# A change to a kernel

A Trainium2 kernel in raw Bass. Each change is traced through the code before it is run; then its result is given, and at the end why.

## The inputs

The reference program's inputs, by name, type and shape:

~~~text
x: float32 [32, 32, 512]
cond_512: float32 [32, 64]
L0_cond_weights: float32 [4, 32, 32, 3]
L0_cond_biases: float32 [4, 32]
L0_cond_mod_w: float32 [4, 32, 64]
L0_cond_mod_b: float32 [4, 32]
L0_attn_w_qkv: float32 [1536, 512]
L0_attn_b_qkv: float32 [1536]
L0_attn_w_out: float32 [512, 512]
L0_attn_b_out: float32 [512]
L0_cond2_weights: float32 [4, 32, 32, 3]
L0_cond2_biases: float32 [4, 32]
L0_cond2_mod_w: float32 [4, 32, 64]
L0_cond2_mod_b: float32 [4, 32]
L0_ffn_gate: float32 [8, 16]
L0_ffn_kernel: float32 [512, 512]
L0_ffn_bias: float32 [512]
L0_ffn_lora_A: float32 [16, 32, 512]
L0_ffn_lora_B: float32 [16, 512, 32]
L0_ffn_lora_A_shared: float32 [32, 512]
L0_ffn_lora_B_shared: float32 [512, 32]
~~~

## The kernel

This version passes the check below. Parts that the changes do not touch are left out, as marked.

~~~python
from contextlib import ExitStack
import numpy as np
import concourse.bass as bass
from concourse import mybir
F32 = mybir.dt.float32
F32R = mybir.dt.float32r
ALU = mybir.AluOpType
ACT = mybir.ActivationFunctionType
AX_X = mybir.AxisListType.X
B, C, L = 32, 32, 512
STYLE = 64
TAPS, PH = 3, 4
M = L // PH
MP = M + 2
G, GB = 8, 4
HG = G // 2
NL = 4
TILE_B = (5, 4, 7, 6)
HEADS, HD = 32, 16
NT = L // 128
NQKV = 3 * NT
LORAS, RANK = 16, 32
# ... lines 23 to 25 left out
BLUR = [0.125, 0.375, 0.375, 0.125]
# ... lines 27 to 29 left out
C_SEL = C_MASK + 8
# ... lines 31 to 35 left out
S_T, S_MB, N_S = NL * PH * C, NL * PH * C + B, NL * PH * C + B + NL
def shape_constants():
# ... lines 38 to 40 left out
    for h in range(HEADS):
        bias = slopes[h] * (k - (C - 1)).astype(np.float32)
# ... lines 43 to 45 left out
    out[:, C_SEL:C_SEL + C] = np.tile(np.eye(C), (4, 1))
    return out
def pack_chain(w, b, mw, mb, style):
# ... lines 49 to 51 left out
    out[:, W_T:W_T + TAPS * NL * C] = np.tile(wt.reshape(C, -1), (PH, 1))
    out[:, W_UP:W_UP + TAPS * C] = np.tile(w[1].transpose(0, 2, 1).reshape(C, -1), (PH, 1))
    for at, l, phases in ((W_T1, 0, range(PH)), (W_T3, 2, range(PH)), (W_T3B, 2, TILE_B)):
        for i, p in enumerate(phases):
            for j, s in enumerate(phases):
                if abs(p - s) <= 1:
                    out[C * i:C * i + C, at + C * j:at + C * j + C] = w[l, :, :, p - s + 1].T
    out[:, W_CB:W_CB + NL] = np.tile(b.T, (PH, 1))
    out[:, W_B4:W_B4 + C] = b[3][None, :]
# ... lines 61 to 64 left out
def build(nc, x, xph, chain_w, chain_s, w_qkvT, bqk_d, b_qkv, w_outT, b_out, gates, ffn_w, ffn_b,
          lora_a, lora_bT, lora_asT, lora_bsT, consts, out):
    ctx = ExitStack()
    with ctx:
        def sb(name, shape, dtype=F32):
            return ctx.enter_context(nc.sbuf_tensor(name, shape, dtype))
        def sb_at(name, offset, shape, dtype=F32):
            return nc.alloc_sbuf_tensor_at(name, shape, dtype, offset=offset), offset + 4 * int(np.prod(shape[1:]))
        def sem(name):
            return ctx.enter_context(nc.semaphore(name))
        acc = ctx.enter_context(nc.psum_tensor("acc", [128, BANKS, 512], F32))
# ... lines 76 to 83 stand in the diff
        ct_at = nc.sbuf_base
        cT = sb("cT", [128, HG, PH, 128])
        cL, _ = sb_at("cL", ct_at, [128, HG, PH, 128], F32R)
        cH = sb("cH", [128, HG, PH, 128], F32R)
        qT = sb("qT", [128, NT, 2, 128])
        kT = sb("kT", [128, NT, 2, 128])
        km = sb("km", [128, NT, 8, 128])
        v2 = sb("v2", [128, 2, 2, L])
        S = sb("S", [128, 2, HEADS * C])
        pblk = sb("pblk", [128, 2, 16, 128])
        stat = sb("stat", [128, 2, 2, HEADS])
        oT = sb("oT", [128, 2, NT * 128])
        w_at = nc.sbuf_base
        wqkvT = sb("wqkvT", [128, PH, NQKV * 128])
        wL, _ = sb_at("wL", w_at, [128, PH, NQKV * 128], F32R)
        wh_at = nc.sbuf_base
# ... lines 100 to 109 stand in the diff
        cbr, b4row = chw[:, W_CB:W_B4], chw[:, W_B4:N_W]
# ... lines 111 to 117 stand in the diff
        sin = sb("sin", [128, G])
        tabA = sb("tabA", [128, 3, B])
        tabB = sb("tabB", [128, 3, B])
        edge = sb("edge", [128, B])
        scale32 = sb("scale32", [32, 128])
        d4row = sb("d4row", [128, B, C])
        gsm = sb("gsm", [128, NT, G])
        kmf = km[:, :, :, :].rearrange("p a b c -> p (a b c)")
        la_nat = kmf[:, 0:2048].rearrange("p (t l) -> p t l", t=4)
        lbT = kmf[:, 2048:4096].rearrange("p (t l) -> p t l", t=4)
        gmat = qT[:, :, :, :].rearrange("p a b c -> p (a b c)").rearrange("p (t g r) -> p t g r", t=4, g=G)
        kff, _ = sb_at("kff", w_at, [128, PH, L])
        kL, at = sb_at("kL", w_at, [128, PH, L], F32R)
        kH, at = sb_at("kH", at, [128, PH, L], F32R)
        aT, at = sb_at("aT", wh_at, [128, PH, G + 1, RANK])
        bT4, at = sb_at("bT4", at, [128, 2, L])
        bT, at = sb_at("bT", at, [64, 2, L])
        axT, at = sb_at("axT", at, [64, 2, 128])
        c2H, at = sb_at("c2H", at, [128, 2, PH * 128], F32R)
        c2L, at = sb_at("c2L", at, [128, 2, PH * 128], F32R)
        assert at <= wh_at + 4 * PH * NQKV * 128
        inside = z3[:, 0, :, :, 1:1 + M]
# ... lines 140 to 142 left out
        w2sum = z2[0:32, 0, 0, :, 1:1 + M].rearrange("p l (a i) -> p l a i", a=PH)
        w2sq, w2one = z2[0:32, 0, 1, 0:TAPS, 1:1 + M], z2[0:32, 0, 1, TAPS, 1:1 + M]
        d4diag = z2[0:32, 1, :, :, 1:1 + M]
        yout = xs[:, :, :, :].rearrange("p n s m -> p n (s m)")
        scratch = nc.dram_tensor("scratch", (G, 128, PH, M), F32, kind="Internal").ap()
        acc_ready = sem("acc_ready")
        const_in, x_in = sem("const_in"), [sem(f"x_in{i}") for i in range(G)]
        chs_in, chw_in = [sem(f"chs_in{i}") for i in range(2)], [sem(f"chw_in{i}") for i in range(2)]
        wide_in, wqkv_in, wo_in, kff_in, lora_in, gate_in = (
            sem(n) for n in ("wide_in", "wqkv_in", "wo_in", "kff_in", "lora_in", "gate_in"))
# ... lines 153 to 161 stand in the diff
        scored, added, pv_half, cleared = sem("scored"), sem("added"), sem("pv_half"), sem("cleared")
        km_ready = [sem(f"km_ready{t}") for t in range(NT)]
        shifted, exp_done, pblk_ready = sem("shifted"), sem("exp_done"), sem("pblk_ready")
        oT_ready, x1_ready, xf_ready = sem("oT_ready"), sem("x1_ready"), sem("xf_ready")
        ax_ready, bt_ready, y_ready = sem("ax_ready"), sem("bt_ready"), sem("y_ready")
        y_out = [sem(f"y_out{i}") for i in range(2)]
        dve_done, act_done, pool_done = sem("dve_done"), sem("act_done"), sem("pool_done")
        style_ready, sq_ready, var_read, diag_ready = (sem(n) for n in ("style_ready", "sq_ready", "var_read", "diag_ready"))
        sqrt_ready = sem("sqrt_ready")
# ... lines 171 to 176 stand in the diff
            for name in names.split():
# ... lines 178 to 189 stand in the diff
                       "Y.2 L2.7 L4.4 Y.3 L4.5 AX.4 L3.6 Y.4 AX.5 Y.5 L4.6 L4.7 AX.6 AX.7 Y.6 Y.7")
        banks_of = {"PA": 1, "PB": 1, "PC": 2, "L1": 2, "L2": 2, "L3": 4, "L4": 1, "LORA": 1, "QK": 4, "V": 1, "SC": 2, "PV": 1,
                    "OUT": 1, "AX": 1, "Y": 1}
        first_use, n = {}, 0
        for step in order:
            first_use[step] = n
            n += banks_of[step[0]]
        exp_after, norm_after, turn_after = {}, {}, {}
        for g in range(G):
            at = order.index(("SC", 0, g))
            exp_after[at + 1] = g
            later = at + {4: 5}.get(g, 4 - g % 2)
            norm_after[later] = g
            turn_after[max(later, order.index(("PV", 0, g - 1)) if g else 0)] = g
        assert len(exp_after) == len(norm_after) == len(turn_after) == G
        def bank(step, i=0):
            return acc[:, (first_use[step] + i) % BANKS, :]
        def take(pe, step, i=0):
            u = first_use[step] + i
# ... lines 209 to 211 left out
            return bank(step, i)
        def filled(eng, step, i=0):
            eng.wait_ge(acc_ready, first_use[step] + i + 1)
            return bank(step, i)
        def nth(c, g):
# ... lines 217 to 222 stand in the diff
                "PA": lambda: [(style_ready, c + 1)],
                "PB": lambda: [(var_read, c + 1)],
                "PC": lambda: [(d4_ready, c + 1), (d4_ready, c + 1)],
                "L1": lambda: [(z1_ready, nth(c, g)), (z1_ready, nth(c, g + 1))],
                "L2": lambda: [(z2_ready[i], nth(c, g)) for i in range(2)],
                "L3": lambda: [(z3_ready[i % 2], nth(c, g + i // 2)) for i in range(4)],
                "L4": lambda: [(ct_ready, nth(c, g))],
                "LORA": lambda: [(lprep, g + 2)],
                "QK": lambda: [(k_ready, g + 1), (k_ready, g + 2), (q_ready, g + 1), (q_ready, g + 2)],
                "V": lambda: [(v_ready, g + 1)],
                "SC": lambda: [(scored, 2 * g + 1), (scored, 2 * g + 2)],
                "PV": lambda: [(oT_ready, g + 1)],
                "OUT": lambda: [(added, g + 1)],
                "AX": lambda: [(ax_ready, g + 1)],
                "Y": lambda: [(y_ready, g + 1)],
            }[kind]()
        released = [r for step in order for r in readers(step)]
        assert len(released) == n
# ... lines 241 to 287 stand in the diff
            for i in range(2):
                sp.wait_ge(y_out[i], 16 * (G // 2))
        @block.tensor
        def _(pe):
            mm = nc.tensor.matmul
            def project_style(step, c):
                a = take(pe, step)
                pe.wait_ge(chs_in[c], 16)
                for l in range(NL):
                    last = mm(a[:, B * l:B * l + B], mwT[:, l, :], styT, start=True, stop=True)
                last.then_inc(acc_ready, 1)
            def sum_squares(step, c):
                a = take(pe, step)
                pe.wait_ge(sq_ready, c + 1)
                for l in range(NL):
                    last = mm(a[:, B * l:B * l + B], w2sum[:, l].rearrange("p a b -> p (a b)"), sq[:, l, :],
                              start=True, stop=True)
                last.then_inc(acc_ready, 1)
            def demod_rows(step, c):
# ... lines 307 to 309 left out
                for i in range(2):
                    a = take(pe, step, i)
                    mm(a, scale32[:, :], d4diag[:, i],
                       start=True, stop=True).then_inc(acc_ready, 1)
            def layer1(step, c, g):
                a = [take(pe, step, 0), take(pe, step, 1)]
                for i in range(2):
# ... lines 317 to 329 stand in the diff
                after(0)
                before(1).then_inc(acc_ready, 2)
# ... lines 332 to 344 stand in the diff
                    a.append((take(pe, step, 2 * i), take(pe, step, 2 * i + 1)))
                    z.append((z2[:, 0, (g + i) % 2], z2[:, 1, (g + i) % 2]))
                    pe.wait_ge(z2_fixed, nth(c, g + i))
                    mm(a[i][0], t3, z[i][0][:, :, 1:1 + M], start=True, stop=False, skip_group_check=True)
                    mm(a[i][1], t3b, z[i][1][:, :, 1:1 + M], start=True, stop=False, skip_group_check=True)
                def edge_product(i, tile, src, dst, tap, shift):
                    return mm(a[i][tile][dst:dst + 32, :], wT[src:src + 32, tap, 2, :],
                              z[i][1 - tile][src:src + 32, :, shift:shift + M], start=False, stop=shift == 1,
                              tile_position=(src, dst), skip_group_check=True)
# ... lines 354 to 368 left out
                before_4(0).then_inc(acc_ready, 4)
            def layer4(step, c, g):
                a = take(pe, step)
                pe.wait_ge(halo_ready, nth(c, g))
# ... lines 373 to 376 left out
                last.then_inc(acc_ready, 1)
            def lora(step, i):
# ... lines 379 to 392 left out
                last.then_inc(acc_ready, 1)
# ... lines 394 to 402 left out
            def keys_queries(step, g):
# ... lines 404 to 406 left out
                at = g % HG
                tokens = [z[:, at:at + 2].rearrange("p g s n -> p s g n") for z in (cH, cL)]
                for i in range(4):
# ... lines 410 to 414 left out
                    last.then_inc(acc_ready, 1)
            def values_of_tokens(step, g):
                a = take(pe, step)
                split_products(a, (wH[:, :, 2 * L:3 * L], wL[:, :, 2 * L:3 * L]),
                               (cH[:, g % HG], cL[:, g % HG])).then_inc(acc_ready, 1)
            def scores(step, g):
                a = [take(pe, step, 0), take(pe, step, 1)]
                pe.wait_ge(q_ready, g - g % 2 + 2)
                for t in range(NT):
# ... lines 424 to 428 left out
                    if t % 2:
                        last.then_inc(acc_ready, 1)
            def values(step, g):
                a = take(pe, step)
                for r2 in range(2):
                    pe.wait_ge(pblk_ready, 2 * g + r2 + 1)
                    for t in (2 * r2, 2 * r2 + 1):
                        for e in range(2):
                            for j in range(4):
                                col = (8 * t + 2 * j) * HD
                                last = mm(a[32 * j:32 * j + 32, 128 * t:128 * t + 128], v2[:, g % 2, e, col:col + 32],
                                          pblk[:, r2, 8 * (t % 2) + 2 * j + e, :], start=e == 0, stop=e == 1,
                                          tile_position=(0, 32 * j))
                    if r2 == 0:
                        last.then_inc(pv_half, 1)
                last.then_inc(acc_ready, 1)
            def output(step, g):
# ... lines 446 to 451 left out
                last.then_inc(acc_ready, 1)
            def low_rank(step, g):
# ... lines 454 to 456 left out
                pe.wait_ge(ct_ready, nth(1, g))
                for s in range(PH):
                    for i, gi in enumerate((g, G)):
                        last = mm(a[32 * i:32 * i + 32, 0:128], aT[:, s, gi, :], cT[:, g % HG, s, :], start=s == 0, stop=s == 3,
                                  tile_position=(0, 32 * i))
                last.then_inc(acc_ready, 1)
            def feed_forward(step, g):
# ... lines 464 to 471 left out
                split_products(a, (kH, kL), parts, first=False).then_inc(acc_ready, 1)
            for step in order:
# ... lines 474 to 495 left out
                elif kind == "LORA":
                    lora(step, g)
                elif kind == "QK":
                    keys_queries(step, g)
                elif kind == "V":
                    values_of_tokens(step, g)
                elif kind == "SC":
                    scores(step, g)
                elif kind == "PV":
                    values(step, g)
                elif kind == "OUT":
                    output(step, g)
                elif kind == "AX":
                    low_rank(step, g)
                else:
# ... lines 511 to 529 stand in the diff
                if kind == "PB":
                    act.wait_ge(var_read, c + 1)
                    nc.scalar.activation(dv[:, 1].rearrange("p a b -> p (a b)"), dv[:, 0].rearrange("p a b -> p (a b)"),
                                         ACT.Sqrt).then_inc(sqrt_ready, 1)
                elif kind == "L1":
# ... lines 535 to 537 left out
                elif kind == "L2":
                    for i in range(1 if by_dve(c, g) else 2):
                        scaled(z2[:, i, g % 2], step, i, c, g, 1).then_inc(z2_ready[i], 1)
                elif kind == "L3":
                    for i in (0, 2) if by_dve(c, g) else range(4):
                        scaled(z3[:, i % 2, (g + i // 2) % 2], step, i, c, g + i // 2, 2).then_inc(z3_ready[i % 2], 1)
                elif kind == "PV":
                    a = filled(act, step)
                    nc.scalar.activation(oT[:, g % 2, :], a, ACT.Copy).then_inc(oT_ready, 1)
                elif kind == "AX":
                    a = filled(act, step)
                    nc.scalar.activation(axT[0:64, g % 2, :], a[0:64, 0:128], ACT.Copy).then_inc(ax_ready, 1)
                    if g >= 2:
                        act.wait_ge(acc_ready, first_use[("Y", 1, g - 2)] + 1)
# ... lines 552 to 558 left out
        def _(pool):
            tt = nc.gpsimd.tensor_tensor
            steps = [0]
            def after(ins):
                steps[0] += 1
                ins.then_inc(pool_done, 1)
                pool.wait_ge(pool_done, steps[0])
            def masked_keys(g):
                mask = const[:, C_MASK:C_MASK + 8].unsqueeze(2).broadcast_to((128, 8, 128))
                if g >= 1:
                    pool.wait_ge(acc_ready, first_use[("SC", 0, g - 1)] + 2)
                for t in range(NT):
                    pool.wait_ge(k_ready, g - g % 2 + t // 2 + 1)
# ... lines 572 to 579 stand in the diff
            last.then_inc(zeros, 1)
            pool.wait_ge(zeros, 1)
            nc.gpsimd.memset(t2[:, :, :, :], 0.0)
            nc.gpsimd.memset(t4[:, :, :, :], 0.0)
            nc.gpsimd.memset(scale32[:, :], SCALE).then_inc(zeros, 1)
            pool.wait_ge(zeros, 2)
            nc.gpsimd.memset(pblk[:, :, :, :].rearrange("p a b c -> p (a b c)"), 0.0).then_inc(cleared, 1)
            pool.wait_ge(cleared, 1)
            for step in order:
# ... lines 589 to 607 stand in the diff
                    pool.wait_ge(taps_ready, 2 * c + 2)
                    for p in range(PH):
                        q = slice(32 * p, 32 * p + 32)
                        for i, n in enumerate((p, TILE_B[p], p + 8 if p < 2 else TILE_B[p] - 8)):
# ... lines 612 to 615 left out
                            if (p, i) < (PH - 1, 2):
                                after(tile)
# ... lines 618 to 622 left out
                elif kind == "L2":
                    pool.wait_ge(z2_ready[0], nth(c, g))
                    pool.wait_ge(z2_ready[1], nth(c, g))
                    at = slice(GB * g, GB * g + GB)
                    first, last = z2[0:32, 0, g % 2, :, 1], z2[64:96, 1, g % 2, :, M]
                    after(tt(first, first, edge[0:32, at], ALU.subtract))
                    tt(last, last, edge[64:96, at], ALU.subtract).then_inc(z2_fixed, 1)
                    pool.wait_ge(z2_fixed, nth(c, g))
                elif kind == "L3":
                    for g in (g, g + 1):
                        if nth(c, g) > 2:
                            before = nth(c, g) - 3
                            pool.wait_ge(acc_ready, first_use[("L4", before // G, before % G)] + 1)
                        pool.wait_ge(z3_ready[0], nth(c, g))
                        pool.wait_ge(z3_ready[1], nth(c, g))
                        after(nc.gpsimd.tensor_copy(halo[0:64, g % 2], z3[0:64, 0, g % 2, :, 2:2 + M]))
                        nc.gpsimd.tensor_copy(halo[64:128, g % 2], z3[64:128, 1, g % 2, :, 0:M]).then_inc(halo_ready, 1)
                        pool.wait_ge(halo_ready, nth(c, g))
                elif kind == "QK":
# ... lines 642 to 648 stand in the diff
        @block.vector
        def _(dve):
            v = nc.vector
            tt, stt, ts, copy = v.tensor_tensor, v.scalar_tensor_tensor, v.tensor_scalar, v.tensor_copy
            links = [0]
            def link(ins):
                links[0] += 1
# ... lines 656 to 663 stand in the diff
                    dve.wait_ge(xs_out[g % 2], 16 * (g // 2))
                ts(xs[:, g % 2], xres[:, g, :].rearrange("p (m s) -> p s m", s=PH), sin[:, g:g + 1], None,
                   ALU.mult).then_inc(xs_ready, 1)
            def style_scales(step, c):
                if c == 0:
                    square_sums(c)
                a = filled(dve, step)
                tt(stab2[:, c], a[:, 0:NL * B].rearrange("p (l b) -> p l b", l=NL),
                   mbr.unsqueeze(2).broadcast_to((128, NL, B)), ALU.add).then_inc(style_ready, 1)
                dve.wait_ge(style_ready, c + 1)
                if c == 0:
                    tt(sq[:, :, :], stab2[0:32, 0], stab2[0:32, 0], ALU.mult).then_inc(sq_ready, 1)
                    scale_first(0)
                else:
                    for j in range(GB):
                        last = copy(sin[32 * j:32 * j + 32, :], stab2[32 * j:32 * j + 32, 1, 0, :].rearrange("p (g j) -> p j g", j=GB)[:, j, :])
                    link(last)
            def square_sums(c):
                dve.wait_ge(chw_in[c], 16)
                taps = wT[0:32].rearrange("p k l o -> p k (l o)")
                link(tt(w2sq, taps, taps, ALU.mult))
                link(v.tensor_reduce(w2one, w2sq.rearrange("p k n -> p n k"), AX_X, ALU.add))
                copy(w2sum[:, :, :, :], w2one.rearrange("p (l o) -> p l o", l=NL).unsqueeze(2).broadcast_to((32, NL, PH, C)))
            def tables(step, c):
                stab = stab2[:, c]
# ... lines 689 to 698 stand in the diff
                dve.wait_ge(var_read, c + 1)
                d = dd[:, :, :].rearrange("p a b -> p (a b)")
                if c == 0:
                    scale_first(1)
                dve.wait_ge(sqrt_ready, c + 1)
                link(v.reciprocal(flat[1], flat[1]))
                link(tt(flat[2], flat[1], flat[1], ALU.mult))
                link(tt(flat[2], flat[2], flat[0], ALU.mult))
                link(ts(flat[2], flat[2], -0.5, 1.5, ALU.mult, ALU.add))
                link(tt(d, flat[1], flat[2], ALU.mult))
                b = [cbr[:, l:l + 1] for l in range(NL)]
                stt(tabA[:, 0, :], dd[:, 0, :], SCALE, dd[:, 1, :], ALU.mult, ALU.mult)
                ts(tabB[:, 0, :], dd[:, 1, :], b[0], None, ALU.mult)
                stt(tabA[:, 1, :], stab[:, 1, :], SCALE, stab[:, 2, :], ALU.mult, ALU.mult)
                ts(tabB[:, 1, :], stab[:, 2, :], b[1], 2.0, ALU.mult, ALU.mult)
                ts(edge[:, :], stab[:, 2, :], b[1], 2.0 * BLUR_EDGE, ALU.mult, ALU.mult)
# ... lines 715 to 722 stand in the diff
                              dd[0:32, 3, 16 * i:16 * i + 16].rearrange("p (j b) -> p j b", b=4).unsqueeze(3).broadcast_to((32, 4, 4, C)),
                              const[0:32, C_SEL:C_SEL + C].unsqueeze(1).unsqueeze(1).broadcast_to((32, 4, 4, C)), ALU.mult)
                last.then_inc(diag_ready, 1)
                for j in range(4):
                    dst = taps4[:, 3 - j:6 - j, :]
                    tap = stt(dst, wT[:, :, 3, :], BLUR[j], dst, ALU.mult, ALU.add)
                    if j < 3:
                        link(tap)
                tap.then_inc(taps_ready, 1)
            def scale_rows(step, c):
                for i in range(2):
                    a = filled(dve, step, i)
                    last = copy(d4row[:, 16 * i:16 * i + 16, :].rearrange("p b o -> p (b o)"), a)
                last.then_inc(d4_ready, 1)
            def lora_gates():
                dve.wait_ge(gate_in, 16)
                sel = const[:, C_SEL:C_SEL + C].unsqueeze(1).broadcast_to((128, G, RANK))
                for t in range(4):
                    last = tt(gmat[:, t], gsm[:, t, :].unsqueeze(2).broadcast_to((128, G, RANK)), sel, ALU.mult)
                last.then_inc(lprep, 1)
            def lora(step, i):
                a = filled(dve, step)
                if i < 2:
# ... lines 746 to 751 stand in the diff
                    at = GB * g + b
                    last = ts(z[:, 1, g % 2, b, 1:1 + M], a[:, M * b:M * b + M], tabA[:, layer, at:at + 1],
                              tabB[:, layer, at:at + 1], ALU.mult, ALU.add)
                last.then_inc(ready, 1)
            def down_out(step, c, g):
                a = filled(dve, step)
                view = cT[:, g % HG].rearrange("p s (b o) -> p b s o", b=GB)
                for b in range(GB):
                    last = tt(view[:, b], a[:, 128 * b:128 * b + 128].rearrange("p (s o) -> p s o", s=PH),
                              d4row[:, GB * g + b, :].unsqueeze(1).broadcast_to((128, PH, C)), ALU.mult)
                link(last)
                flat = cT[:, g % HG].rearrange("p s (b o) -> p (s b) o", b=GB)
                whole = tt(flat, flat, b4row[:, :].unsqueeze(1).broadcast_to((128, PH * GB, C)), ALU.add)
                whole.then_inc(ct_ready, 1)
                if c == 0:
                    dve.wait_ge(ct_ready, g + 1)
                    split(cH[:, g % HG], cL[:, g % HG], cT[:, g % HG]).then_inc(c_split, 1)
            def split(high, low, whole):
                link(copy(high, whole))
# ... lines 771 to 774 left out
                split(wH[:, s, :], wL[:, s, :], wqkvT[:, s, :]).then_inc(w_split, 1)
            def split_second(g):
                if g >= 2:
                    dve.wait_ge(acc_ready, first_use[("Y", 1, g - 2)] + 1)
                dve.wait_ge(ct_ready, nth(1, g))
# ... lines 780 to 786 stand in the diff
                    bias = bqk[:, NT * (1 - is_q) + 2 * half:NT * (1 - is_q) + 2 * half + 2]
                    tt((qT if is_q else kT)[:, 2 * half:2 * half + 2].rearrange("p t g n -> p t (g n)"),
                       a.rearrange("p (t n) -> p t n", t=2), bias.unsqueeze(2).broadcast_to((128, 2, 256)),
                       ALU.add).then_inc(q_ready if is_q else k_ready, 1)
            def values_of_tokens(step, g):
                if g == 0:
                    dve.wait_ge(cleared, 2)
                a = filled(dve, step)
                for e in range(2):
                    pick = lambda ap: ap.rearrange("p (n e d) -> p e n d", e=2, d=HD)[:, e]
                    last = tt(pick(v2[:, g % 2, e, :]), pick(a), pick(bv_row), ALU.add)
                last.then_inc(v_ready, 1)
            def scores(step, g):
                for i in range(2):
                    a = filled(dve, step, i)
                    half = slice(512 * i, 512 * i + 512)
                    stt(S[:, g % 2, half], a, QK_SCALE, const[:, C_ALIBI + 512 * i:C_ALIBI + 512 * i + 512], ALU.mult,
                        ALU.add).then_inc(scored, 1)
                dve.wait_ge(scored, 2 * g + 2)
                rows_ = S[:, g % 2, :].rearrange("p (h k) -> p h k", k=C)
                link(v.tensor_reduce(stat[:, 0, g % 2, :], rows_, AX_X, ALU.max))
                tt(rows_, rows_, stat[:, 0, g % 2, :].unsqueeze(2).broadcast_to((128, HEADS, C)), ALU.subtract).then_inc(shifted, 1)
            def normalise(g):
                dve.wait_ge(exp_done, g + 1)
                rows_ = S[:, g % 2, :].rearrange("p (h k) -> p h k", k=C)
# ... lines 812 to 814 left out
            def turn(g):
                for r2 in range(2):
                    if g >= 1:
                        if r2 == 0:
                            dve.wait_ge(pv_half, g)
                        else:
                            dve.wait_ge(acc_ready, first_use[("PV", 0, g - 1)] + 1)
                    for b in range(GB):
                        q = slice(32 * b, 32 * b + 32)
                        last = v.transpose(pblk[q, r2, :, 32 * b:32 * b + 32],
                                           S[q, g % 2, 512 * r2:512 * r2 + 512].rearrange("p (h k) -> p h k", k=C))
                    last.then_inc(pblk_ready, 1)
            def residual(step, g):
                a = filled(dve, step)
                dve.wait_ge(x_in[g], 16)
                tt(xres[:, g, :], xres[:, g, :], a, ALU.add).then_inc(added, 1)
                dve.wait_ge(added, g + 1)
                link(tt(xres[:, g, :], xres[:, g, :], bo_row, ALU.add))
                scale_second(g)
            def last_sum(step, g):
                a = filled(dve, step)
                dve.wait_ge(xf_ready, g + 1)
                if g >= 2:
                    dve.wait_ge(y_out[g % 2], 16 * (g // 2))
# ... lines 839 to 846 stand in the diff
                    style_scales(step, c)
                elif kind == "PB":
                    tables(step, c)
                elif kind == "PC":
# ... lines 851 to 859 stand in the diff
                        scaled_tile_b(z3, z3_ready[1], step, 2 * i + 1, c, g + i, 2)
                elif kind == "L4":
                    down_out(step, c, g)
                elif kind == "QK":
                    keys_queries(step, g)
                elif kind == "V":
                    values_of_tokens(step, g)
                elif kind == "SC":
                    scores(step, g)
                elif kind == "OUT":
                    residual(step, g)
                    if g == HG - 1:
                        square_sums(1)
                        tt(sq[:, :, :], stab2[0:32, 1], stab2[0:32, 1], ALU.mult).then_inc(sq_ready, 1)
                elif kind == "PV" and g == G - 1:
# ... lines 875 to 927 left out
~~~

## The check

Each version is built for the chip and then run in the instruction-level simulator with its race detector on. The run must end, and the outputs must be finite and agree with the reference within bounds. A version can fail by a data race, a semaphore race, a deadlock, NaN or inf, wrong values, a read of memory that it has not written, or a refusal by the build. The simulator fills memory that was never written with NaN and refuses most reads of bytes that still belong to an earlier tile.

## Change 1, to the kernel above

~~~diff
--- before.py
+++ after.py
@@ -76,8 +76,9 @@
         const = sb("const", [128, N_CONST])
         xres = sb("xres", [128, G, L])
         xs = sb("xs", [128, 2, PH, M])
-        xp = sb("xp", [128, HG, GB, MP])
-        z1 = xp
+        xp = sb("xp", [128, 2, GB, MP])
+        z1a = sb("z1a", [128, 2, GB, M + 1])
+        z1b = sb("z1b", [128, 2, GB, M])
         z2 = sb("z2", [128, 2, 2, GB, MP])
         z3 = sb("z3", [128, 2, 2, GB, MP])
         halo = sb("halo", [128, 2, GB, M])
@@ -100,10 +101,11 @@
         wH = sb("wH", [128, PH, NQKV * 128], F32R)
         woT = sb("woT", [128, NT, L])
         bqk = sb("bqk", [128, 2 * NT])
-        rows = sb("rows", [128, 3, L])
-        bv_row, bo_row, bf_row = rows[:, 0, :], rows[:, 1, :], rows[:, 2, :]
+        rows = sb("rows", [128, 2, L])
+        bv_row, bo_row = rows[:, 0, :], rows[:, 1, :]
+        bf_row = bv_row
         chw = sb("chw", [128, N_W])
-        chs = sb("chs", [128, N_S])
+        chs = km[:, :, :, :].rearrange("p a b c -> p (a b c)")[:, 0:N_S]
         wT = chw[:, W_T:W_UP].rearrange("p (k l o) -> p k l o", k=TAPS, l=NL)
         w_up = chw[:, W_UP:W_T1].rearrange("p (k i) -> p k i", k=TAPS)
         t1, t3, t3b = chw[:, W_T1:W_T3], chw[:, W_T3:W_T3B], chw[:, W_T3B:W_CB]
@@ -111,7 +113,7 @@
         mwT = chs[0:STYLE, 0:S_T].rearrange("p (l n) -> p l n", l=NL)
         styT, mbr = chs[0:STYLE, S_T:S_MB], chs[:, S_MB:N_S]
         stab2 = sb("stab", [128, 2, NL, B])
-        taps2 = sb("taps2", [128, 7, C])
+        taps2 = sb("taps2", [128, 6, C])
         taps4 = sb("taps4", [128, 6, C])
         t2 = sb("t2", [128, 2, PH, C])
         t4 = sb("t4", [128, 3, PH, C])
@@ -153,9 +155,9 @@
         zeros = sem("zeros")
         xs_ready = sem("xs_ready")
         xs_out = [sem(f"xs_out{i}") for i in range(2)]
-        xp_in = [sem(f"xp_in{i}") for i in range(HG)]
+        xp_in = [sem(f"xp_in{i}") for i in range(2)]
         x_scaled = sem("x_scaled")
-        z1_ready = sem("z1_ready")
+        z1a_done, z1b_done, z1_ready = sem("z1a_done"), sem("z1b_done"), sem("z1_ready")
         z2_ready, z3_ready = [sem(f"z2_ready{i}") for i in range(2)], [sem(f"z3_ready{i}") for i in range(2)]
         z2_fixed, halo_ready = sem("z2_fixed"), sem("halo_ready")
         ct_ready, q_ready, k_ready, v_ready = (sem(n) for n in ("ct_ready", "q_ready", "k_ready", "v_ready"))
@@ -171,6 +173,7 @@
         tab_ready, taps_ready, t2_ready, t4_ready, d4_ready = (
             sem(n) for n in ("tab_ready", "taps_ready", "t2_ready", "t4_ready", "d4_ready"))
         w_split, c_split, c2_split, k_split = (sem(n) for n in ("w_split", "c_split", "c2_split", "k_split"))
+        bf_in = sem("bf_in")
         lprep = sem("lprep")
         def of(c, names):
             steps = []
@@ -178,12 +181,12 @@
                 kind, g = name.split(".")
                 steps.append((kind, c, int(g)))
             return steps
-        order = of(0, "PA.0 PB.0 L1.0 L1.2 PC.0 L2.0 L2.1 L3.0 L2.2 L2.3 L4.0 L4.1 L3.2")
-        order += of(1, "PA.0") + of(0, "QK.0 V.0 V.1 L4.2 L4.3 SC.0 L1.4 L1.6 L2.4 L2.5 SC.1")
-        order += of(0, "QK.2 L3.4 PV.0 V.2 L2.6 OUT.0 L4.4 SC.2 PV.1 V.3 L4.5 OUT.1 L2.7 SC.3 L3.6")
+        order = of(0, "PA.0 PB.0 L1.0 PC.0 L2.0 L2.1 L1.2 L3.0 L2.2 L2.3 L4.0 L4.1 L3.2") + of(1, "PA.0")
+        order += of(0, "QK.0 L1.4 V.0 V.1 L4.2 L2.4 L4.3 L2.5 SC.0 L1.6 L3.4 L2.6 SC.1")
+        order += of(0, "QK.2 PV.0 V.2 L2.7 OUT.0 L4.4 SC.2 PV.1 V.3 L4.5 OUT.1 L3.6 SC.3")
         order += of(0, "QK.4 PV.2 V.4 L4.6 OUT.2 SC.4 PV.3 V.5 L4.7 OUT.3 SC.5")
-        order += of(1, "PB.0") + of(0, "QK.6 PV.4 V.6 OUT.4") + of(1, "PC.0 L1.0 L1.2")
-        order += of(0, "SC.6") + of(1, "L2.0") + of(0, "PV.5 V.7") + of(1, "L2.1") + of(0, "OUT.5") + of(1, "L3.0")
+        order += of(1, "PB.0") + of(0, "QK.6 PV.4 V.6 OUT.4") + of(1, "PC.0 L1.0") + of(0, "SC.6 PV.5")
+        order += of(1, "L2.0") + of(0, "V.7") + of(1, "L2.1 L1.2") + of(0, "OUT.5") + of(1, "L3.0")
         order += of(0, "SC.7") + of(1, "L2.2") + of(0, "PV.6") + of(1, "L2.3") + of(0, "OUT.6") + of(1, "L4.0 L4.1")
         order += of(0, "PV.7") + of(1, "L3.2") + of(0, "OUT.7")
         order += of(1, "LORA.0 LORA.1 L4.2 LORA.2 LORA.3 L4.3 AX.0 L1.4 AX.1 Y.0 AX.2 Y.1 L2.4 L2.5 L1.6 L3.4 AX.3 L2.6 "
@@ -217,6 +220,10 @@
             return 8 * c + g + 1
         def by_dve(c, g):
             return (c, g) in [(0, 0), (0, 1), (0, 2), (0, 3), (1, 4), (1, 5), (1, 6), (1, 7)]
+        def z1_free(eng, c, g):
+            before = nth(c, g) - 3
+            if before >= 0:
+                eng.wait_ge(acc_ready, first_use[("L2", before // G, before % G)] + 2)
         def readers(step):
             kind, c, g = step
             return {
@@ -241,47 +248,60 @@
         block = ctx.enter_context(nc.Block())
         @block.sync
         def _(sp):
+            def input_free(c, g):
+                before = nth(c, g) - 3
+                if before >= 0:
+                    pair = before % G - before % 2
+                    sp.wait_ge(acc_ready, first_use[("L1", before // G, pair)] + 2)
             def first_input(g):
-                sp.dma_start(xp[:, g % HG, :, 1:1 + M], xph[g]).then_inc(xp_in[g % HG], 16)
+                input_free(0, g)
+                sp.dma_start(xp[:, g % 2, :, 1:1 + M], xph[g]).then_inc(xp_in[g % 2], 16)
+            def second_input(g):
+                sp.wait_ge(xs_out[g % 2], 16 * (g // 2 + 1))
+                input_free(1, g)
+                for p in range(PH):
+                    sp.dma_start(xp[32 * p:32 * p + 32, g % 2, :, 1:1 + M],
+                                 scratch[g, :, p, :].rearrange("(b c) m -> c b m", b=GB)).then_inc(xp_in[g % 2], 16)
             sp.dma_start(chs[:, :], chain_s[0]).then_inc(chs_in[0], 16)
-            for g in range(HG):
-                first_input(g)
+            first_input(0)
+            first_input(1)
             sp.dma_start(const[:, :], consts).then_inc(const_in, 16)
             sp.dma_start(gsm[:, :, :], gates).then_inc(gate_in, 16)
             sp.dma_start(wqkvT[:, :, :], w_qkvT).then_inc(wqkv_in, 16)
+            sp.wait_ge(style_ready, 1)
+            sp.dma_start(chs[:, :], chain_s[1]).then_inc(chs_in[1], 16)
+            first_input(2)
+            first_input(3)
             sp.dma_start(bqk[:, :], bqk_d).then_inc(wide_in, 16)
             sp.dma_start(bv_row, b_qkv[2 * L:3 * L].partition_broadcast(128)).then_inc(wide_in, 16)
             sp.dma_start(bo_row, b_out.partition_broadcast(128)).then_inc(wide_in, 16)
-            sp.dma_start(bf_row, ffn_b.partition_broadcast(128)).then_inc(wide_in, 16)
-            sp.wait_ge(style_ready, 1)
-            sp.dma_start(chs[:, :], chain_s[1]).then_inc(chs_in[1], 16)
-            for g in range(HG, G):
-                sp.wait_ge(acc_ready, first_use[("L2", 0, g - HG)] + 2)
-                first_input(g)
+            first_input(4)
+            first_input(5)
             for g in range(G):
                 sp.dma_start(xres[:, g, :], x[GB * g:GB * g + GB].rearrange("b c l -> (b c) l")).then_inc(x_in[g], 16)
             sp.dma_start(woT[:, :, :], w_outT).then_inc(wo_in, 16)
+            first_input(6)
+            first_input(7)
             for g in range(G):
-                if g == HG - 1:
+                sp.wait_ge(xs_ready, g + 1)
+                sp.dma_start(scratch[g], xs[:, g % 2]).then_inc(xs_out[g % 2], 16)
+                if g == 2:
                     sp.wait_ge(ct_ready, G)
                     sp.dma_start(chw[:, :], chain_w[1]).then_inc(chw_in[1], 16)
-                sp.wait_ge(xs_ready, g + 1)
-                sp.dma_start(scratch[g], xs[:, g % 2]).then_inc(xs_out[g % 2], 16)
-                sp.wait_ge(xs_out[g % 2], 16 * (g // 2 + 1))
-                before = nth(1, g) - HG - 1
-                sp.wait_ge(acc_ready, first_use[("L2", before // G, before % G)] + 2)
-                for p in range(PH):
-                    sp.dma_start(xp[32 * p:32 * p + 32, g % HG, :, 1:1 + M],
-                                 scratch[g, :, p, :].rearrange("(b c) m -> c b m", b=GB)).then_inc(xp_in[g % HG], 16)
+                if g >= 1:
+                    second_input(g - 1)
                 if g == 5:
                     sp.wait_ge(acc_ready, first_use[("V", 0, G - 1)] + 1)
                     sp.dma_start(kff[:, :, :], ffn_w.rearrange("(m s) o -> m s o", s=PH)).then_inc(kff_in, 16)
                     sp.dma_start(aT[:, :, G, :], lora_asT).then_inc(lora_in, 16)
                     for i in range(2):
                         sp.dma_start(bT[32:64, i, :], lora_bsT).then_inc(lora_in, 16)
+                    sp.wait_ge(v_ready, G)
+                    sp.dma_start(bf_row, ffn_b.partition_broadcast(128)).then_inc(bf_in, 16)
                     sp.wait_ge(acc_ready, first_use[("SC", 0, G - 1)] + 2)
                     sp.dma_start(la_nat, lora_a.rearrange("(t n) r l -> (n r) t l", n=4)).then_inc(lora_in, 16)
                     sp.dma_start(lbT, lora_bT).then_inc(lora_in, 16)
+            second_input(G - 1)
             for g in range(G):
                 sp.wait_ge(y_ready, g + 1)
                 sp.dma_start(out[GB * g:GB * g + GB].rearrange("b c l -> (b c) l"), yout[:, g % 2, :]).then_inc(y_out[g % 2], 16)
@@ -317,13 +337,13 @@
                     if c == 0:
                         pe.wait_ge(x_scaled, g + i + 1)
                     else:
-                        pe.wait_ge(xp_in[(g + i) % HG], 16 * 2 + 64 * ((g + i) // HG + 1))
-                    mm(a[i], t1[:], xp[:, (g + i) % HG, :, 1:1 + M], start=True, stop=False, skip_group_check=True)
+                        pe.wait_ge(xp_in[(g + i) % 2], 16 * HG + 64 * ((g + i) // 2 + 1))
+                    mm(a[i], t1[:], xp[:, (g + i) % 2, :, 1:1 + M], start=True, stop=False, skip_group_check=True)
                 def before(i):
-                    return mm(a[i][0:32, :], wT[96:128, 2, 0, :], xp[96:128, (g + i) % HG, :, 0:M], start=False,
+                    return mm(a[i][0:32, :], wT[96:128, 2, 0, :], xp[96:128, (g + i) % 2, :, 0:M], start=False,
                               stop=False, tile_position=(96, 0), skip_group_check=True)
                 def after(i):
-                    return mm(a[i][96:128, :], wT[0:32, 0, 0, :], xp[0:32, (g + i) % HG, :, 2:2 + M], start=False,
+                    return mm(a[i][96:128, :], wT[0:32, 0, 0, :], xp[0:32, (g + i) % 2, :, 2:2 + M], start=False,
                               stop=True, tile_position=(0, 96), skip_group_check=True)
                 before(0)
                 after(1)
@@ -332,13 +352,8 @@
             def layer2(step, c, g):
                 a, b = take(pe, step, 0), take(pe, step, 1)
                 pe.wait_ge(z1_ready, nth(c, g))
-                src = z1[:, g % HG]
-                mm(a, t2[:, 0].rearrange("p a b -> p (a b)"), src[:, :, 1:1 + M], start=True, stop=False, skip_group_check=True)
-                mm(b, t2[:, 1].rearrange("p a b -> p (a b)"), src[:, :, 1:1 + M], start=True, stop=False, skip_group_check=True)
-                mm(a[0:64, :], taps2[96:128, 5:7, :].rearrange("p a b -> p (a b)"), src[96:128, :, 0:M], start=False, stop=True,
-                   tile_position=(96, 0), skip_group_check=True).then_inc(acc_ready, 1)
-                mm(b[64:128, :], taps2[0:32, 0:2, :].rearrange("p a b -> p (a b)"), src[0:32, :, 2:2 + M], start=False, stop=True,
-                   tile_position=(0, 64), skip_group_check=True).then_inc(acc_ready, 1)
+                for i, (out_, src) in enumerate(((a, z1a[:, g % 2, :, 0:M]), (b, z1b[:, g % 2]))):
+                    mm(out_, t2[:, i].rearrange("p a b -> p (a b)"), src, start=True, stop=True).then_inc(acc_ready, 1)
             def layer3(step, c, g):
                 a, z = [], []
                 for i in range(2):
@@ -511,19 +526,22 @@
                     feed_forward(step, g)
         @block.scalar
         def _(act):
-            def scaled(dst, step, i, c, g, layer, tile_rows=None):
+            def scaled(dst, step, i, c, g, layer, rows_=slice(0, 128), pad=1):
                 a = filled(act, step, i)
                 for b in range(GB):
                     at = GB * g + b
-                    last = nc.scalar.activation(dst[:, b, 1:1 + M], a[:, M * b:M * b + M], ACT.Identity,
-                                                bias=tabB[:, layer, at:at + 1], scale=tabA[:, layer, at:at + 1])
+                    last = nc.scalar.activation(dst[rows_, b, pad:pad + M], a[rows_, M * b:M * b + M], ACT.Identity,
+                                                bias=tabB[rows_, layer, at:at + 1], scale=tabA[rows_, layer, at:at + 1])
                 return last
             def exponentials(g):
                 act.wait_ge(shifted, g + 1)
                 nc.scalar.activation(S[:, g % 2, :], S[:, g % 2, :], ACT.Exp).then_inc(exp_done, 1)
             def input_to_z1(step, c, g):
                 for i in range(2):
-                    scaled(z1[:, (g + i) % HG], step, i, c, g + i, 0).then_inc(z1_ready, 1)
+                    z1_free(act, c, g + i)
+                    scaled(z1a[:, (g + i) % 2], step, i, c, g + i, 0, slice(0, 96), 0).then_inc(z1a_done, 1)
+                    if not by_dve(c, g):
+                        scaled(z1b[:, (g + i) % 2], step, i, c, g + i, 0, pad=0).then_inc(z1b_done, 1)
             nc.scalar.dma_start(chw[:, :], chain_w[0]).then_inc(chw_in[0], 16)
             for n, step in enumerate(order):
                 kind, c, g = step
@@ -572,8 +590,11 @@
                     tt(km[:, t], kT[:, t, g % 2, :].unsqueeze(1).broadcast_to((128, 8, 128)), mask,
                        ALU.mult).then_inc(km_ready[t], 1)
                     pool.wait_ge(km_ready[t], g + 1)
+            after(nc.gpsimd.memset(z1a[96:128, :, :, 0], 0.0))
+            after(nc.gpsimd.memset(z1a[0:32, :, :, M], 0.0))
             for pad in (0, MP - 1):
                 nc.gpsimd.memset(xp[:, :, :, pad], 0.0)
+            for pad in (0, MP - 1):
                 for z in (z2, z3):
                     for i in range(2):
                         last = nc.gpsimd.memset(z[:, i, :, :, pad], 0.0)
@@ -589,19 +610,17 @@
                 kind, c, g = step
                 if kind == "PB":
                     pool.wait_ge(taps_ready, 2 * c + 1)
-                    for p in range(PH):
-                        q = slice(32 * p, 32 * p + 32)
-                        lo, hi = max(0, 2 * p - 2), min(PH, 2 * p + 4)
-                        if lo < hi:
-                            after(nc.gpsimd.tensor_copy(t2[q, 0, lo:hi, :], taps2[q, lo - 2 * p + 3:hi - 2 * p + 3, :]))
-                        lo, hi = max(PH, 2 * p - 2), min(2 * PH, 2 * p + 4)
+                    for row, (pa, pb) in enumerate(((0, 4), (1, 1), (2, 2), (-1, 3))):
+                        q = slice(32 * row, 32 * row + 32)
+                        lo, hi = max(0, 2 * pa - 2), min(PH, 2 * pa + 4)
+                        after(nc.gpsimd.tensor_copy(t2[q, 0, lo:hi, :], taps2[q, lo - 2 * pa + 2:hi - 2 * pa + 2, :]))
+                        lo, hi = max(PH, 2 * pb - 2), min(2 * PH, 2 * pb + 4)
                         for odd in range(2):
-                            if lo < hi:
-                                at = lo + 1 - odd - 2 * p + 3
-                                tile = nc.gpsimd.tensor_copy(t2[q, 1, lo - PH + odd:hi - PH:2, :],
-                                                             taps2[q, at:at + hi - lo - 1:2, :])
-                                if (p, odd) < (PH - 1, 1):
-                                    after(tile)
+                            at = lo + 1 - odd - 2 * pb + 2
+                            tile = nc.gpsimd.tensor_copy(t2[q, 1, lo - PH + odd:hi - PH:2, :],
+                                                         taps2[q, at:at + hi - lo - 1:2, :])
+                            if (row, odd) < (PH - 1, 1):
+                                after(tile)
                     tile.then_inc(t2_ready, 1)
                     pool.wait_ge(t2_ready, c + 1)
                 elif kind == "PC":
@@ -642,7 +661,9 @@
                     masked_keys(g)
                 elif kind == "SC" and g % 2 == 0:
                     masked_keys(g + 1)
-                elif kind == "OUT":
+                elif kind == "AX":
+                    if g == 0:
+                        pool.wait_ge(bf_in, 16)
                     pool.wait_ge(xs_ready, g + 1)
                     tt(xres[:, g, :], xres[:, g, :], bf_row, ALU.add).then_inc(xf_ready, 1)
                     pool.wait_ge(xf_ready, g + 1)
@@ -656,8 +677,8 @@
                 ins.then_inc(dve_done, 1)
                 dve.wait_ge(dve_done, links[0])
             def scale_first(g):
-                dve.wait_ge(xp_in[g % HG], 16 * (g // HG + 1))
-                part = xp[:, g % HG, :, 1:1 + M]
+                dve.wait_ge(xp_in[g % 2], 16 * (g // 2 + 1))
+                part = xp[:, g % 2, :, 1:1 + M]
                 tt(part, part, stab2[:, 0, 0, GB * g:GB * g + GB].unsqueeze(2).broadcast_to((128, GB, M)), ALU.mult).then_inc(x_scaled, 1)
             def scale_second(g):
                 if g >= 2:
@@ -689,10 +710,11 @@
                 v.memset(taps4[:, :, :], 0.0)
                 link(v.memset(taps2[:, :, :], 0.0))
                 for j in range(4):
-                    dst = taps2[:, 4 - j:7 - j, :]
+                    dst = taps2[:, 3 - j:6 - j, :]
                     tap = stt(dst, w_up[:], 2.0 * BLUR[j], dst, ALU.mult, ALU.add)
-                    link(tap)
-                copy(taps2[:, 0, :], taps2[:, 2, :]).then_inc(taps_ready, 1)
+                    if j < 3:
+                        link(tap)
+                tap.then_inc(taps_ready, 1)
                 a = filled(dve, step)
                 flat = [dv[:, i].rearrange("p a b -> p (a b)") for i in range(3)]
                 ts(flat[0], a[:, 0:NL * B], SCALE * SCALE, EPS, ALU.mult, ALU.add).then_inc(var_read, 1)
@@ -715,8 +737,6 @@
                 stt(tabA[:, 2, :], dd[:, 2, :], SCALE, stab[:, 3, :], ALU.mult, ALU.mult)
                 ts(tabB[:, 2, :], stab[:, 3, :], b[2], None, ALU.mult).then_inc(tab_ready, 1)
                 if c == 0:
-                    scale_first(2)
-                    scale_first(3)
                     dve.wait_ge(const_in, 16)
                 for i in range(2):
                     last = tt(d4diag[:, i].rearrange("p j (b o) -> p j b o", o=C),
@@ -746,6 +766,21 @@
                     copy(aT[:, 2 * i:2 * i + 2, 0:G, :], a.rearrange("p (s g r) -> p s g r", s=2, g=G)).then_inc(lprep, 1)
                 else:
                     copy(bT4[:, i - 2, :], a).then_inc(lprep, 1)
+            def shifted_phases(step, c, g):
+                for i in range(2):
+                    n_, slot = nth(c, g + i), (g + i) % 2
+                    if by_dve(c, g):
+                        z1_free(dve, c, g + i)
+                        a = filled(dve, step, i)
+                        for b in range(GB):
+                            at = GB * (g + i) + b
+                            last = ts(z1b[:, slot, b, :], a[:, M * b:M * b + M], tabA[:, 0, at:at + 1],
+                                      tabB[:, 0, at:at + 1], ALU.mult, ALU.add)
+                        last.then_inc(z1b_done, 1)
+                    dve.wait_ge(z1b_done, n_)
+                    copy(z1a[96:128, slot, :, 1:M], z1b[96:128, slot, :, 0:M - 1])
+                    dve.wait_ge(z1a_done, n_)
+                    copy(z1b[0:32, slot, :, :], z1a[0:32, slot, :, 1:1 + M]).then_inc(z1_ready, 1)
             def scaled_tile_b(z, ready, step, i, c, g, layer):
                 a = filled(dve, step, i)
                 for b in range(GB):
@@ -780,7 +815,7 @@
                 split(c2H[:, g % 2], c2L[:, g % 2], cT[:, g % HG].rearrange("p s n -> p (s n)")).then_inc(c2_split, 1)
             def keys_queries(step, g):
                 if g == 0:
-                    dve.wait_ge(wide_in, 64)
+                    dve.wait_ge(wide_in, 48)
                 for i in range(4):
                     a = filled(dve, step, i)
                     half, is_q = i % 2, i // 2
@@ -839,8 +874,8 @@
                 else:
                     dve.wait_ge(xs_out[g], 16 * (G // 2))
                 tt(yout[:, g % 2, :], a, xres[:, g, :], ALU.add).then_inc(y_ready, 1)
-            weights_after = {order.index(step): s for s, step in enumerate(of(0, "L1.2 PC.0 L2.0 L2.2"))}
-            scale_after = {order.index(step): g for g, step in zip(range(HG, G), of(0, "L2.1 L2.3 L4.1 L4.3"))}
+            weights_after = {order.index(step): s for s, step in enumerate(of(0, "PC.0 L2.0 L2.1 L2.2"))}
+            scale_after = {order.index(step): g for g, step in zip(range(2, G), of(0, "PC.0 L2.0 L2.2 L2.3 L2.4 L2.5"))}
             for n, step in enumerate(order):
                 kind, c, g = step
                 if kind == "PA":
@@ -851,9 +886,11 @@
                     scale_rows(step, c)
                 elif kind == "LORA":
                     lora(step, g)
-                elif kind == "L2" and by_dve(c, g):
+                elif kind == "L1":
                     if g == 0:
                         dve.wait_ge(tab_ready, c + 1)
+                    shifted_phases(step, c, g)
+                elif kind == "L2" and by_dve(c, g):
                     scaled_tile_b(z2, z2_ready[1], step, 1, c, g, 1)
                 elif kind == "L3" and by_dve(c, g):
                     for i in range(2):
~~~

### Trace

1. Hunks in order.
- `xp` shrinks to 2 slots; `z1a` and `z1b` are new and `z1` is gone.
- `rows` drops to 2, with `bf_row = bv_row`; `chs` becomes a slice of `km`; `taps2` has 6 columns.
- `xp_in` has 2 semaphores; `z1a_done`, `z1b_done` and `bf_in` are new.
- `order` is rearranged and `z1_free` is new.
- SP: `input_free`, `second_input`, moved loads.
- PE: layer 1 uses `% 2` slots; layer 2 is one full matmul per bank.
- ACT: `scaled` takes rows and pad; L1 writes `z1a` and sometimes `z1b`.
- Pool: pad memsets, `t2` assembly, the bias add moved to AX.
- DVE: tap offsets, `shifted_phases`, `wide_in` 48, the `scale_after` and `weights_after` lists.

2. Space per partition. `xp` goes from 8320 to 4160 B, `z1a` adds 2·4·129·4 = 4128 and `z1b` adds 4096. `rows` gives back 2048, `chs` 548·4 = 2192, `taps2` 128. The net is −304 B, so the build has room.

3. Does `chs` inside `km` collide with the masked keys? Its 548 floats lie in `km[:, 0]`. The second load waits `style_ready` 1, after both reads of the first content. PA.1 is read by PE and then by the DVE add, which is waited by `dve.wait_ge(style_ready, c + 1)`. Pool's first `km` write waits `k_ready` from QK.0, later on DVE. `la_nat` comes after SC.7. Ordered.

4. Is `bf_row` loaded over a live `bv_row`? The load follows `sp.wait_ge(v_ready, G)`, which is the last V add. Pool waits `bf_in` 16 at AX.0. The `wide_in` increments are now bqk, bv and bo, 48 in all, matching the new wait. `last_sum` waits `xf_ready`, and each Y.g follows AX.g. This holds.

5. `xp` ring. For g=2, `before` = 0 gives L1(0,0)+2. For g=4 and g=5, it gives L1.2. For c=1, g=0, `before` = 6 gives L1.6. `xp_in[0]` reaches 64 after c=0, and the first c=1 trip waits 64+64 = 128, equal to `16 * HG + 64 * 1`. Each slot has one load set in flight, because `input_free` waits on its last consumer.

6. Can SP stall the others? L1.2 needs inputs 2 and 3, scaled after PC.0 and L2.0, loaded after L1.0. Inputs 4 and 5 need L1.2 and are scaled after L2.2 and L2.3. Inputs 6 and 7 need L1.4 and are scaled after L2.4 and L2.5, before L1.6. For c=1, inputs 0 and 1 arrive in trips g=1 and g=2, needing OUT.2 and `ct_ready` 8 (L4.7, before OUT.3). That is also before DVE blocks on `chw_in[1]`. Trip 5 waits L1(1,2), V.7 and SC.7, none of which needs input 5. Inputs 6 and 7 wait L1(1,4), whose inputs come in trips 5 and 6. No cycle.

7. Order indices. SC.0..7 lie at 22, 26, 33, 39, 45, 50, 58, 66. Normalise and turn fall after 26, 29, 37, 42, 50, 53, 62, 69, all distinct. PV.0..7 lie at 28, 34, 41, 46, 53, 59, 68, 73, each after its turn. The length asserts hold. SC.2 at 33 follows turn 0, and SC.7 at 66 follows turn 5 at 53. L2.2 follows L3.0, L2.4 follows L3.2, L2.6 follows L3.4; L3.4 follows L4.3, and L3.6 follows L4.5. V.2 follows PV.0 and V.7 follows PV.5.

8. `t2`. New index = out − 2·phase + 2. Tile A needs phases −1..2. Row 3 (pa = −1) has lo 0, hi 2 and source 4:6. Tile B needs 1..4. Row 0 (pb = 4) has lo 6, hi 8; odd 0 gives source 1 into slot 2, phase 7, and 7−8+2 = 1. Row 2 gives sources 3, 5 into slots 0, 2 (phases 5, 7). Row 3 gives 1, 3. All agree with `TILE_B`. `taps_ready` still gains 1 here, so 2c+1 stands.

9. `z1` contents. ACT writes rows 0:96 of `z1a`, columns 0..127. Row block 3 gets phase 3 one position earlier in 1:M, with column 0 zero. `z1b` rows 0:32 take `z1a` columns 1..128, and column 128 is the memset zero. The memset completes before `zeros` rises. The line by which PE or DVE waits on `zeros` is left out.

10. `z1b_done` is raised by DVE for counts 1–4 and 13–16, and by ACT for 5–12. At count 5, ACT waits `filled` for L1.4, which PE issues after L2.3, and that waited `z1_ready` 4. The handover is ordered, as is the one at 13. Slot reuse: L1.2 follows L2.0 and L2.1, L1.6 follows L2.4 and L2.5, and L1(1,0) follows L2.6 and L2.7. `z1_free` can be met.

11. Who reads the L1 banks? In the passing code ACT alone did. For L1.0, `by_dve(0, 0)` is true. ACT runs `scaled(z1a[...], step, i, ..., slice(0, 96), 0)`, which reads `a[rows_, ...]` of bank(L1.0, i), quadrants 0–2. DVE runs `a = filled(dve, step, i)` and then four `ts(z1b[:, slot, b, :], a[:, M * b:M * b + M], ...)`, reading quadrants 0–3 of the same bank.

12. Does anything order these two? ACT waits `acc_ready`, and so does DVE, for the same value, both through `filled`; layer 1 raises it by 2 at once. At g=0 and g=1, `z1_free` waits on nothing. `tab_ready` is a common start. DVE waits `z1a_done` only after its `ts` reads, before the last copy; ACT never waits `z1b_done`. For i=1, DVE has seen `z1a_done` for i=0 only, while ACT moves straight to bank 1. The same happens for L1.2, L1(1,4) and L1(1,6). The Trainium skill (PSUM — Partial Sum Buffer) says two different engines in one bank and quadrant at once collide, ScalarE reading against VectorE reading included, with wrong data. The suspicion stands.

13. Does the other path share the fault? With `by_dve` false, ACT makes both reads in its own queue, and DVE touches only SBUF. L2 and L3 keep one engine per bank. The release waits `z1_ready`, after both reads, so PE's next write is safe.

14. Weighing. Rings, counts, taps and order all close. What remains is the pair of unordered reads of each L1 bank by ACT and DVE, first met at L1.0 and built into every `by_dve` trip. Both accesses are reads, so the values alone would not show it in a simulator that ignores banks. The forecast is a PSUM bank conflict, with a pass as the alternative if read against read is not reported.

Verdict before the run: it fails with a data race (chance of passing: 36 in 100).

### Result

The version failed with a data race.

~~~text
PsumBankConflict: PSUM bank conflict (core 0): DVE READ(acc) and the earlier Activation READ(acc) both use PSUM bank 2, partitions 0-31, and nothing orders them: the earlier instruction is Activation instruction #6 and engine DVE is only synchronized with Activation instructions through #2.
Prior Instruction I-2034 : ACT Activation out=[dt.float32@z1a_set+387:[[1032, 96], [1, 128]]] in=[dt.float32@acc_set+1408:[[4096, 96], [1, 128]], dt.float32@tabB_set+3:[[96, 96], [1, 1]], dt.float32@tabA_set+3:[[96, 96], [1, 1]], 0] func=ActivationFunctionType.Identity  update:S[z1a_done]++1
Current Instruction I-2988 : DVE TensorScalarPtr wait:S[acc_ready]>=3 out=[dt.float32@z1b_set:[[1024, 128], [1, 128]]] in=[dt.float32@acc_set+1024:[[4096, 128], [1, 128]], dt.float32@tabA_set:[[96, 128], [1, 1]], dt.float32@tabB_set:[[96, 128], [1, 1]]] op0=AluOpType.mult reverse0=False op1=AluOpType.add reverse1=False apply_transpose=False is_tensor_scalar_addr=False is_scalar_tensor_tensor=False is_tensor_tensor_scan=False negate_second_output=False 
~~~

## Trying a fix

Steps 11 and 12 found this fault. DVE instruction I-2988, a `ts` into `z1b` waiting on `acc_ready` 3, and Activation instruction I-2034, writing `z1a`, both read bank 2; DVE knows Activation only through #2, not #6. The `z1a_done` wait must precede the `ts` reads.

~~~diff
--- before.py
+++ after.py
@@ -770,4 +770,5 @@
                 for i in range(2):
                     n_, slot = nth(c, g + i), (g + i) % 2
+                    dve.wait_ge(z1a_done, n_)
                     if by_dve(c, g):
                         z1_free(dve, c, g + i)
@@ -780,5 +781,4 @@
                     dve.wait_ge(z1b_done, n_)
                     copy(z1a[96:128, slot, :, 1:M], z1b[96:128, slot, :, 0:M - 1])
-                    dve.wait_ge(z1a_done, n_)
                     copy(z1b[0:32, slot, :, :], z1a[0:32, slot, :, 1:1 + M]).then_inc(z1_ready, 1)
             def scaled_tile_b(z, ready, step, i, c, g, layer):
~~~

`z1a_done` at `n_` is raised by the last ACT read of that bank, so each DVE read follows it; while DVE reads bank 0 of a pair, ACT is in bank 1. ACT never waits for `z1b_done`, and DVE already waited for this count within the same step, so no cycle appears. No buffer or count changes. The remaining risk is a second fault that the first one hid, such as the pad memsets or a wait in a left-out line. Chance of passing: 80 in 100.

The patched version passed the check.

The run confirms that taking `dve.wait_ge(z1a_done, n_)` before the `ts` reads closes the race; the patched version was not run on a chip. It cures the fault. What it gives up is the overlap of ACT's and DVE's reads of one L1 bank; the split of the work stays. With `by_dve` false no order is added, since ACT raises `z1b_done` after `z1a_done`. The one edit serves every `by_dve` trip.

## Why change 1 failed

The rule is in the Trainium skill's PSUM page: a ScalarE read and a VectorE read of one bank and 32-partition quadrant at the same time collide, with error 1004 and mostly wrong data. ACT's rows 0:96 share three quadrants with DVE's read. Before the change ACT alone read the L1 banks. A chip would be harmed whenever the reads overlap (not run).

The trace in hindsight. Steps 11 and 12 decided it: both engines read the L1.0 banks, and nothing orders the `ts` reads after ACT's. The space sum of −304 B, the `xp_in` count of 128, the SC and PV indices and the tap offsets all recount.

Step 12 calls `tab_ready` "a common start"; ACT's wait for it would be in left-out lines, so that half is a guess, and the conflict does not need it. Step 9 left open who waits on `zeros`. The patched version still reads the pad column M of `z1a` in `copy(z1b[0:32, slot, :, :], z1a[0:32, slot, :, 1:1 + M])` and passed, so some order covers that read, likely a wait in a left-out line. Step 14 doubted whether read against read is reported; the message shows that it is.

To carry over. When a change splits the evacuation of one PSUM bank between ScalarE and VectorE, look for a semaphore that orders their accesses in every shared 32-partition quadrant, even when both only read. A common wait on the matmul does not order them against each other.
